# A change to a kernel

A Trainium2 kernel in Tile. Each change is traced through the code before it is run; then its result is given, and at the end why.

## The inputs

The reference program's inputs, by name, type and shape:

~~~text
x: float32 [64, 64, 512]
cond_1024: float32 [64, 256]
L0_cond_W3: float32 [256, 512]
L0_cond_b3: float32 [512]
L0_cond_W2: float32 [512, 512]
L0_cond_b2: float32 [512]
L0_ffn_W_base: float32 [512, 512]
L0_ffn_b_base: float32 [512]
L0_ffn_A_s: float32 [512, 16]
L0_ffn_B_s: float32 [16, 512]
L0_ffn_A_r: float32 [6, 512, 16]
L0_ffn_B_r: float32 [6, 16, 512]
L0_ffn_W_router: float32 [512, 6]
L0_ffn_b_router: float32 [6]
~~~

## The kernel

This version passes the check below.

~~~python
from contextlib import ExitStack
import concourse.bass as bass
import concourse.tile as tile
from concourse import mybir
from concourse.bass import ts
from concourse.masks import make_identity
from concourse._compat import with_exitstack
F32 = mybir.dt.float32
AF = mybir.ActivationFunctionType
ALU = mybir.AluOpType
AX = mybir.AxisListType
PSUM = bass.MemoryType.PSUM
P = 128
B, N, D, Q = 64, 64, 512, 256
E, R, TOP_K = 6, 16, 2
T = B * N
TB = 512
NB = T // (2 * TB)
BB = 2 * TB // N
NH = N // 2
NS = TB // P
NC = D // P
KH = NC // 2
DH = D // 2
NQ = Q // P
G = E + 1
GR = G * R
HC = GR + E
@with_exitstack
def adaln_ffn(ctx: ExitStack, tc: tile.TileContext, xa, x0, x1, head, w3, w2, wb, a, bcat, br, outT):
    nc = tc.nc
    const = ctx.enter_context(tc.tile_pool(name="const", bufs=1))
    xpool = ctx.enter_context(tc.tile_pool(name="x", bufs=3))
    vpool = ctx.enter_context(tc.tile_pool(name="v", bufs=2))
    mid = ctx.enter_context(tc.tile_pool(name="mid", bufs=1))
    tmp = ctx.enter_context(tc.tile_pool(name="tmp", bufs=2))
    tmp1 = ctx.enter_context(tc.tile_pool(name="tmp1", bufs=1))
    small = ctx.enter_context(tc.tile_pool(name="small", bufs=1))
    ps_p = ctx.enter_context(tc.tile_pool(name="ps_p", bufs=6, space=PSUM))
    ps_h = ctx.enter_context(tc.tile_pool(name="ps_h", bufs=1, space=PSUM))
    outTv = outT.rearrange("k c h p t -> p c k h t")
    xs, vs, ss = {}, {}, {}
    def load_x(k):
        xs[k] = xpool.tile([P, NC, 2, TB], F32, tag="x", name=f"x_{k}")
        for c in range(NC):
            nc.sync.dma_start(xs[k][:, c].rearrange("p h t -> p (h t)"), x1[k - 1, c])
    def first_rows(c):
        return xs[0][:, c].rearrange("p (g h n) -> p g h n", g=2 if c else 4, h=2)
    def rows(k, f, h):
        return first_rows(f)[:, :, h] if k == 0 else split(xs[k][:, f, h])
    def split(t, g=2):
        return t.rearrange("p (g n) -> p g n", g=g)
    def loaded(src, shape, name):
        t = const.tile(shape, F32, tag=name, name=name)
        nc.sync.dma_start(t, src)
        return t
    def load_weight(src, name):
        t = const.tile([P, NC, D], F32, tag=name, name=name)
        for c in range(NC):
            nc.sync.dma_start(t[:, c, :], src[ts(c, P), :])
        return t
    NH0 = NQ * B + 3 * NC
    head_sb = const.tile([P, NH0 + NQ * P], F32, tag="head_sb", name="head_sb")
    cond_sb = head_sb[:, : NQ * B].rearrange("p (c b) -> p c b", c=NQ)
    b3_sb, b2_sb, bb_sb = (head_sb[:, NQ * B + n * NC : NQ * B + (n + 1) * NC] for n in range(3))
    w3_sb = const.tile([P, NC - 1, NQ, P], F32, tag="w3_sb", name="w3_sb")
    w3_of = [head_sb[:, NH0:].rearrange("p (c f) -> p c f", c=NQ)] + [w3_sb[:, f] for f in range(NC - 1)]
    w2_sb = const.tile([P, NC, D], F32, tag="w2_sb", name="w2_sb")
    xs[0] = xpool.tile([P, NC, 2 * TB], F32, tag="x", name="x_0")
    ones = nc.const_aps.tensor(1.0, (P, TB), mybir.dt.bfloat16)
    scratch = const.tile([P, 1], F32, tag="scratch", name="scratch")
    def load_x0(c, g):
        nc.sync.dma_start(xs[0][:, c, ts(g, TB)], x0[2 * c + g - 1])
    def load_xa(n):
        nc.sync.dma_start(xs[0][:, 0, ts(n, TB // 2)], xa[n])
    def load_w2(c):
        nc.sync.dma_start(w2_sb[:, c, :], w2[ts(c, P), :])
    nc.sync.dma_start(head_sb, head)
    nc.scalar.activation(scratch, ones[:, :1], AF.Relu)
    load_xa(0)
    load_w2(0)
    load_xa(1)
    nc.sync.dma_start(w3_sb, w3)
    for c in range(1, NC):
        load_x0(c, 0)
        load_w2(c)
        load_x0(c - 1, 1)
    load_x0(NC - 1, 1)
    a_sb = loaded(a, [P, NC, HC], "a_sb")
    br_sb = loaded(br.partition_broadcast(P), [P, E], "br_sb")
    wb_sb = load_weight(wb, "wb_sb")
    bcat_sb = loaded(bcat, [GR, D], "bcat_sb")
    load_x(1)
    load_x(2)
    ident = const.tile([P, P], F32, tag="ident", name="ident")
    make_identity(nc, ident)
    tri = const.tile([P, E, E], F32, tag="tri", name="tri")
    nc.gpsimd.memset(tri, 0.0)
    for e in range(1, E):
        nc.gpsimd.memset(tri[:, e, :e], 1.0)
    def weight_sums(w, name):
        b11, b12 = w[:, :KH, :DH], w[:, :KH, DH:]
        b21, b22 = w[:, KH:, :DH], w[:, KH:, DH:]
        t = [const.tile([P, KH, DH], F32, tag=f"{name}_{i}", name=f"{name}_{i}") for i in range(4)]
        steps = [
            lambda: nc.vector.tensor_tensor(t[0], b12, b11, ALU.subtract),
            lambda: nc.vector.tensor_tensor(t[1], b22, t[0], ALU.subtract),
            lambda: nc.vector.tensor_tensor(t[2], b22, b12, ALU.subtract),
            lambda: nc.vector.tensor_tensor(t[3], b21, t[1], ALU.subtract),
        ]
        return {1: b11, 2: b21, 3: b22, 4: t[3], 5: t[0], 6: t[1], 7: t[2]}, steps
    def product(ps, i, j, w, s, start=True):
        for c in range(KH):
            nc.tensor.matmul(
                ps, w[i][:, c, ts(j, P)], s[i][:, c, :], start=start and c == 0, stop=c == KH - 1,
                skip_group_check=True,
            )
    q_sb = const.tile([P, NC, B], F32, tag="q_sb", name="q_sb")
    def idle(n):
        p = ps_p.tile([P, TB], F32, tag="pp", name="idle")
        for _ in range(n):
            nc.tensor.matmul(p, ones[:, :P], ones, start=True, stop=True)
    def embed(fs, name):
        pq = ps_h.tile([P, len(fs), B], F32, tag="ph", name=name)
        for n, f in enumerate(fs):
            for c in range(NQ):
                nc.tensor.matmul(
                    pq[:, n], w3_of[f][:, c], cond_sb[:, c, :], start=(c == 0), stop=(c == NQ - 1)
                )
        for n, f in enumerate(fs):
            nc.scalar.activation(q_sb[:, f, :], pq[:, n], AF.Relu, bias=b3_sb[:, f : f + 1])
    def modulate(k):
        vs[k] = v = vpool.tile([P, NC, 2, TB], F32, tag="v", name=f"v_{k}")
        vsum = small.tile([P, NC, BB], F32, tag="vsum", name=f"vsum_{k}")
        nq = small.tile([P, NC, BB], F32, tag="nq", name=f"nq_{k}")
        def sums(c):
            xc = xs[k][:, c].rearrange("p h (b n) -> p b h n", n=NH)
            q = q_sb[:, c, ts(k, BB)]
            nc.vector.tensor_scalar(nq[:, c], q, float(N), None, ALU.mult)
            nc.vector.tensor_reduce(vsum[:, c, :], xc, AX.XY, ALU.add)
            nc.vector.tensor_tensor(vsum[:, c, :], vsum[:, c, :], q, ALU.mult)
        def batches(c, lo, hi):
            for b in range(lo, hi):
                nc.scalar.activation(
                    v[:, c, :, ts(b, NH)], xs[k][:, c, :, ts(b, NH)], AF.Identity,
                    bias=vsum[:, c, b : b + 1], scale=nq[:, c, b : b + 1],
                )
        n = BB // 4
        parts = [(c, lo) for c in range(NC) for lo in range(0, BB, n)]
        steps = [lambda: sums(0)]
        for m, (c, lo) in enumerate(parts):
            if lo == 0 and c + 1 < NC:
                steps.append(lambda c=c, lo=lo: (sums(c + 1), batches(c, lo, lo + n)))
            else:
                steps.append(lambda c=c, lo=lo: batches(c, lo, lo + n))
        return steps
    def batches_of(c, lo, hi):
        x = first_rows(c)
        n = BB // x.shape[1]
        x = x[:, lo // n, :, lo % n * NH : (lo % n + hi - lo) * NH]
        return x.rearrange("p h (b n) -> p h b n", n=NH)
    def batch_sums(vsum, c, lo, hi):
        n = min(hi - lo, BB // first_rows(c).shape[1])
        for b in range(lo, hi, n):
            xc = batches_of(c, b, b + n).rearrange("p h b n -> p b h n")
            nc.vector.tensor_reduce(vsum[:, c, b : b + n], xc, AX.XY, ALU.add)
    def modulate_group(v, vsum, c, lo, hi):
        nb = hi - lo
        batch_sums(vsum, c, lo, hi)
        xc = batches_of(c, lo, hi)
        vc = v[:, c, :, lo * NH : hi * NH].rearrange("p h (b n) -> p h b n", n=NH)
        sc = vsum[:, c, lo:hi]
        for h in range(2):
            nc.vector.scalar_tensor_tensor(
                vc[:, h], xc[:, h], float(N), sc.unsqueeze(2).to_broadcast([P, nb, NH]), ALU.mult, ALU.add
            )
        q = q_sb[:, c, lo:hi].unsqueeze(1).unsqueeze(3).to_broadcast([P, 2, nb, NH])
        nc.vector.tensor_tensor(vc, vc, q, ALU.mult)
    def modulate_scalar(v, vsum, nq, c, lo, hi):
        batch_sums(vsum, c, lo, hi)
        nc.vector.tensor_scalar(nq[:, c, lo:hi], q_sb[:, c, lo:hi], float(N), None, ALU.mult)
        nc.vector.tensor_tensor(vsum[:, c, lo:hi], vsum[:, c, lo:hi], q_sb[:, c, lo:hi], ALU.mult)
        for b in range(lo, hi):
            nc.scalar.activation(
                v[:, c, :, ts(b, NH)], batches_of(c, b, b + 1)[:, :, 0], AF.Identity,
                bias=vsum[:, c, b : b + 1], scale=nq[:, c, b : b + 1],
            )
    def row_sums(a, name, cols=slice(0, TB)):
        a11, a12, a21, a22 = a[:, :KH, 0, cols], a[:, KH:, 0, cols], a[:, :KH, 1, cols], a[:, KH:, 1, cols]
        s = [mid.tile([P, KH, TB], F32, tag=f"{name}{i}", name=f"{name}{i}")[:, :, cols] for i in range(4)]
        steps = [
            lambda: nc.vector.tensor_tensor(s[0], a21, a22, ALU.add),
            lambda: nc.vector.tensor_tensor(s[1], s[0], a11, ALU.subtract),
            lambda: nc.vector.tensor_tensor(s[2], a11, a21, ALU.subtract),
            lambda: nc.vector.tensor_tensor(s[3], a12, s[1], ALU.subtract),
        ]
        return {1: a11, 2: a12, 3: s[3], 4: a22, 5: s[0], 6: s[1], 7: s[2]}, steps
    behind = []
    def fill(n):
        for _ in range(min(n, len(behind))):
            behind.pop(0)()
    def prepare(k):
        behind.extend(modulate(k))
        ss[k], steps = row_sums(vs[k], "s")
        behind.extend(steps)
    def relu(y, f, h, src, cols=slice(0, TB)):
        nc.scalar.activation(y[:, f, h, cols], src, AF.Relu, bias=b2_sb[:, f : f + 1])
    def first_mixed(y):
        vs[0] = v = vpool.tile([P, NC, 2, TB], F32, tag="v", name="v_0")
        vsum = small.tile([P, NC, BB], F32, tag="vsum", name="vsum_0")
        nq = small.tile([P, NC, BB], F32, tag="nq", name="nq_0")
        half, cols = BB // 2, BB // 2 * NH
        other = slice(cols, TB)
        s, s_steps = row_sums(v, "s", other)
        def part(p, c, f, lo, hi):
            nc.tensor.matmul(
                p[:, :, lo * NH : hi * NH], w2_sb[:, c, ts(f, P)], v[:, c, :, lo * NH : hi * NH],
                start=(c == 0 and lo == 0), stop=(c == NC - 1), skip_group_check=True,
            )
        def without_sums(c):
            for j in range(KH):
                nc.tensor.matmul(
                    px[j], w2_sb[:, c, ts(j, P)], v[:, c, 0, other], start=(c == 0), stop=(c % KH == KH - 1),
                    skip_group_check=True,
                )
            if c == KH - 1:
                for j in range(KH):
                    nc.scalar.copy(p1[j], px[j])
        idle(8)
        embed([0], "pq0")
        idle(2)
        p0 = [ps_p.tile([P, 2, cols], F32, tag="pp", name=f"py_{f}") for f in range(NC)]
        px = [ps_p.tile([P, cols], F32, tag="pp", name=f"yx_0_{j}") for j in range(KH)]
        p1 = [mid.tile([P, cols], F32, tag=f"p1_{j}", name=f"p1_0_{j}") for j in range(KH)]
        for c in range(NC):
            pieces = ((0, half // 2), (half // 2, half)) if c == 0 else ((0, half),)
            for lo, hi in pieces:
                modulate_group(v, vsum, c, lo, hi)
                for f in range(NC):
                    part(p0[f], c, f, lo, hi)
                if c == 0 and lo == 0:
                    embed(range(1, NC), "pq")
            if c > 0:
                modulate_scalar(v, vsum, nq, c - 1, half, BB)
            if c == NC - 1:
                modulate_scalar(v, vsum, nq, c, half, BB)
            if c > 1:
                without_sums(c - 2)
        for f in range(NC):
            nc.scalar.activation(y[:, f, :, :cols], p0[f], AF.Relu, bias=b2_sb[:, f : f + 1])
        for c in range(NC - 2, NC):
            without_sums(c)
        for step in t2_steps + s_steps:
            step()
        behind.extend(tb_steps)
        prepare(1)
        fill(1)
        for j in range(KH):
            relu(y, j, 0, px[j], other)
        for j in range(KH):
            f1, f2 = j, KH + j
            bank = lambda n: ps_p.tile([P, cols], F32, tag="pp", name=f"y{n}_0_{j}")
            temp = lambda n: tmp.tile([P, TB], F32, tag=n, name=f"{n}_0_{j}")[:, :cols]
            py, pw, pz = bank("y"), bank("w"), bank("z")
            u, r, r1, r2 = temp("u"), temp("u22"), temp("u21"), temp("u12")
            product(py, 6, j, t2, s)
            nc.vector.tensor_tensor(u, py, p1[j], ALU.add)
            product(pw, 5, j, t2, s)
            nc.vector.tensor_tensor(r, pw, u, ALU.add)
            product(pz, 7, j, t2, s)
            nc.vector.tensor_tensor(r, pz, r, ALU.add)
            relu(y, f2, 1, r, other)
            fill(1)
            product(pw, 3, j, t2, s, start=False)
            nc.vector.tensor_tensor(r2, pw, u, ALU.add)
            relu(y, f2, 0, r2, other)
            fill(1)
            product(pz, 4, j, t2, s, start=False)
            nc.vector.tensor_tensor(r1, pz, u, ALU.add)
            relu(y, f1, 1, r1, other)
            fill(1)
    def first_seven(k, y):
        s = ss[k]
        if k + 1 < NB:
            prepare(k + 1)
        for j in range(KH):
            f1, f2 = j, KH + j
            bank = lambda n: ps_p.tile([P, TB], F32, tag="pp", name=f"y{n}_{k}_{j}")
            temp = lambda n, pool=tmp: pool.tile([P, TB], F32, tag=n, name=f"{n}_{k}_{j}")
            px, py, pw, pz = bank("x"), bank("y"), bank("w"), bank("z")
            p1, u, r, r1, r2 = temp("p1", tmp1), temp("u"), temp("u22"), temp("u21"), temp("u12")
            product(px, 1, j, t2, s)
            nc.scalar.copy(p1, px)
            product(py, 6, j, t2, s)
            nc.vector.tensor_tensor(u, py, p1, ALU.add)
            fill(1)
            product(pw, 5, j, t2, s)
            nc.vector.tensor_tensor(r, pw, u, ALU.add)
            fill(1)
            product(pz, 7, j, t2, s)
            nc.vector.tensor_tensor(r, pz, r, ALU.add)
            relu(y, f2, 1, r)
            fill(2)
            product(px, 2, j, t2, s, start=False)
            relu(y, f1, 0, px)
            product(pw, 3, j, t2, s, start=False)
            nc.vector.tensor_tensor(r2, pw, u, ALU.add)
            relu(y, f2, 0, r2)
            fill(1)
            product(pz, 4, j, t2, s, start=False)
            nc.vector.tensor_tensor(r1, pz, u, ALU.add)
            relu(y, f1, 1, r1)
            fill(1)
    w = const.tile([P, 2 * NS, G], F32, tag="w", name="w")
    nc.gpsimd.memset(w[:, :, 0:1], 1.0)
    def gate(k, ph):
        shape = [P, 2 * NS, E]
        lg = small.tile(shape, F32, tag="lg", name=f"lg_{k}")
        nc.vector.tensor_tensor(
            lg, ph[:, :, GR:HC], br_sb.unsqueeze(1).to_broadcast(shape), ALU.add
        )
        mx = small.tile([P, 2 * NS], F32, tag="mx", name=f"mx_{k}")
        nc.vector.tensor_reduce(mx, lg, AX.X, ALU.max)
        nc.vector.tensor_tensor(lg, lg, mx.unsqueeze(2).to_broadcast(shape), ALU.subtract)
        g = small.tile(shape, F32, tag="g", name=f"g_{k}")
        nc.scalar.activation(g, lg, AF.Exp)
        sm = small.tile([P, 2 * NS], F32, tag="sm", name=f"sm_{k}")
        nc.vector.tensor_reduce(sm, g, AX.X, ALU.add)
        rs = small.tile([P, 2 * NS], F32, tag="rs", name=f"rs_{k}")
        nc.vector.reciprocal(rs, sm)
        nc.vector.tensor_tensor(g, g, rs.unsqueeze(2).to_broadcast(shape), ALU.mult)
        pair = [P, 2 * NS, E, E]
        gj = g.unsqueeze(2).to_broadcast(pair)
        ge = g.unsqueeze(3).to_broadcast(pair)
        gt = small.tile(pair, F32, tag="gt", name=f"gt_{k}")
        eq = small.tile(pair, F32, tag="eq", name=f"eq_{k}")
        nc.vector.tensor_tensor(eq, gj, ge, ALU.is_equal)
        nc.vector.tensor_tensor(gt, gj, ge, ALU.is_gt)
        nc.vector.tensor_tensor(eq, eq, tri.unsqueeze(1).to_broadcast(pair), ALU.mult)
        nc.vector.tensor_tensor(gt, gt, eq, ALU.add)
        rank = small.tile(shape, F32, tag="rank", name=f"rank_{k}")
        nc.vector.tensor_reduce(rank, gt, AX.X, ALU.add)
        nc.vector.scalar_tensor_tensor(w[:, :, 1:G], rank, float(TOP_K), g, ALU.is_lt, ALU.mult)
    def second(k, y, ph):
        sy = sys_[k]
        ps, p1s, us, us22, us21, us12 = {}, {}, {}, {}, {}, {}
        def prod(i, j, name, start=True):
            if start:
                ps[name, j] = ps_p.tile([P, TB], F32, tag="pp", name=f"o{name}_{k}_{j}")
            product(ps[name, j], i, j, tb, sy, start=start)
        def temp(n, j, pool=tmp):
            return pool.tile([P, TB], F32, tag=n, name=f"o{n}_{k}_{j}")
        def copy_p1(j):
            p1s[j] = temp("p1", j, tmp1)
            nc.scalar.copy(p1s[j], ps["x", j])
        def add_u(j):
            us[j] = temp("u", j)
            nc.vector.tensor_tensor(us[j], ps["y", j], p1s[j], ALU.add)
            us22[j], us21[j], us12[j] = temp("u22", j), temp("u21", j), temp("u12", j)
            for t, f, h in ((us22, KH + j, 1), (us21, j, 1), (us12, KH + j, 0)):
                x = rows(k, f, h)
                nc.gpsimd.tensor_tensor(split(t[j], x.shape[1]), split(us[j], x.shape[1]), x, ALU.add)
        def add_r(j):
            nc.vector.tensor_tensor(us22[j], ps["z", j], us22[j], ALU.add)
        def routed(name, j, f, hw):
            nc.tensor.matmul(
                ps[name, j], bcat_sb[:, ts(f, P)], hw, start=False, stop=True, skip_group_check=True
            )
        def finish(f, h, p, add):
            g = add.shape[1]
            nc.vector.scalar_tensor_tensor(add, split(p, g), bb_sb[:, f : f + 1], add, ALU.add, ALU.add)
            nc.sync.dma_start(split(outTv[:, f, k, h], g), add)
        def part(p, cols, i, start):
            for c in range(KH):
                nc.tensor.matmul(
                    p[:, cols], tb[i][:, c, ts(1, P)], sy[i][:, c, cols], start=start and c == 0, stop=False,
                    skip_group_check=True,
                )
        def last_routed(p, cols, hw):
            nc.tensor.matmul(
                p[:, cols], bcat_sb[:, ts(KH + 1, P)], hw[:GR, cols], start=False, stop=True,
                skip_group_check=True,
            )
        def leave(p, cols, h, add, queue):
            f = KH + 1
            nc.vector.scalar_tensor_tensor(
                add[:, cols], p[:, cols], bb_sb[:, f : f + 1], add[:, cols], ALU.add, ALU.add
            )
            queue.dma_start(outTv[:, f, k, h, cols], add[:, cols])
        left = [9]
        def share():
            fill(-(-len(behind) // left[0]))
            left[0] -= 1
        gate(k, ph)
        prod(1, 0, "x")
        copy_p1(0)
        prod(6, 0, "y")
        add_u(0)
        hw = small.tile([P, 2 * NS, GR], F32, tag="hw", name=f"hw_{k}")
        nc.vector.tensor_tensor(
            hw.rearrange("p s (g r) -> p s g r", r=R),
            ph[:, :, :GR].rearrange("p s (g r) -> p s g r", r=R),
            w.unsqueeze(3).to_broadcast([P, 2 * NS, G, R]),
            ALU.mult,
        )
        share()
        prod(7, 0, "z")
        prod(2, 0, "x", start=False)
        add_r(0)
        prod(1, 1, "x")
        copy_p1(1)
        share()
        prod(4, 0, "z", start=False)
        prod(6, 1, "y")
        add_u(1)
        share()
        prod(7, 1, "z")
        pt = ps_h.tile([P, 2 * NS, P], F32, tag="ph", name=f"pt_{k}")
        hwT = small.tile([P, 2, TB], F32, tag="hwT", name=f"hwT_{k}")
        for s in range(2 * NS):
            nc.tensor.transpose(pt[:GR, s, :], hw[:, s, :], ident)
        for h in range(2):
            nc.scalar.copy(hwT[:GR, h], pt[:GR, ts(h, NS)].rearrange("p s t -> p (s t)"))
        hwd = small.tile([P, TB], F32, tag="hwd", name=f"hwd_{k}")
        nc.gpsimd.tensor_tensor(hwd[:GR], hwT[:GR, 0], hwT[:GR, 1], ALU.subtract)
        prod(5, 0, "w")
        add_r(1)
        share()
        routed("x", 0, 0, hwT[:GR, 0])
        finish(0, 0, ps["x", 0], rows(k, 0, 0))
        routed("z", 0, 0, hwT[:GR, 1])
        finish(0, 1, ps["z", 0], split(us21[0]))
        routed("w", 0, KH, hwT[:GR, 1])
        finish(KH, 1, ps["w", 0], split(us22[0]))
        share()
        if k < NB - 1:
            prod(5, 1, "w")
            routed("w", 1, KH + 1, hwT[:GR, 1])
            finish(KH + 1, 1, ps["w", 1], split(us22[1]))
        else:
            last = [(ps_p.tile([P, TB], F32, tag="pp", name=f"last_{lo}"), slice(lo, hi), queue)
                    for lo, hi, queue in ((0, 3 * P, nc.sync), (3 * P, TB, nc.scalar))]
            for p, cols, queue in last:
                part(p, cols, 5, True)
                last_routed(p, cols, hwT[:, 1])
                leave(p, cols, 1, us22[1], queue)
        share()
        prod(2, 1, "x", start=False)
        routed("x", 1, 1, hwT[:GR, 0])
        finish(1, 0, ps["x", 1], rows(k, 1, 0))
        share()
        prod(4, 1, "z", start=False)
        routed("z", 1, 1, hwT[:GR, 1])
        finish(1, 1, ps["z", 1], split(us21[1]))
        share()
        prod(3, 0, "w", start=False)
        routed("w", 0, KH, hwd[:GR])
        finish(KH, 0, ps["w", 0], split(us12[0]))
        share()
        if k < NB - 1:
            prod(3, 1, "w", start=False)
            routed("w", 1, KH + 1, hwd[:GR])
            finish(KH + 1, 0, ps["w", 1], split(us12[1]))
            return
        for p, cols, queue in last:
            part(p, cols, 3, False)
            last_routed(p, cols, hwd)
            leave(p, cols, 0, us12[1], queue)
    sys_ = {}
    t2, t2_steps = weight_sums(w2_sb, "t2")
    tb, tb_steps = weight_sums(wb_sb, "tb")
    for k in range(NB):
        y = mid.tile([P, NC, 2, TB], F32, tag="y", name=f"y_{k}")
        if k == 0:
            first_mixed(y)
        else:
            first_seven(k, y)
        ph = ps_h.tile([P, 2 * NS, P], F32, tag="ph", name=f"ph_{k}")
        for h, s in ((0, 0), (0, 1), (1, 0), (1, 1), (0, 2), (0, 3), (1, 2), (1, 3)):
            for c in range(NC):
                nc.tensor.matmul(
                    ph[:, h * NS + s, :HC], y[:, c, h, ts(s, P)], a_sb[:, c, :],
                    start=(c == 0), stop=(c == NC - 1),
                )
        sys_[k], steps = row_sums(y, "sy")
        for step in steps:
            step()
        if k == 0:
            fill(4)
        second(k, y, ph)
        if k + 3 < NB:
            load_x(k + 3)
def kernel(**inputs):
    import numpy as np
    import concourse.bacc as bacc
    from concourse.bass_utils import run_bass_kernel_spmd
    i = {n: np.asarray(v) for n, v in inputs.items()}
    chunked = lambda b: b.reshape(NC, P).T
    a = np.concatenate(
        [i["L0_ffn_A_s"], i["L0_ffn_A_r"].transpose(1, 0, 2).reshape(D, E * R), i["L0_ffn_W_router"]], axis=1
    )
    w3 = i["L0_cond_W3"].reshape(NQ, P, NC, P).transpose(1, 2, 0, 3)
    grouped = lambda g: i["x"][:BB].reshape(g, BB // g, 2, NH, D).transpose(4, 0, 2, 1, 3).reshape(NC, P, 2 * TB)
    xa = grouped(4)[0, :, :TB].reshape(P, 2, TB // 2).transpose(1, 0, 2)
    first = np.concatenate([grouped(4)[:1], grouped(2)[1:]])
    rest = i["x"][BB:].reshape(NB - 1, BB, 2, NH, D).transpose(4, 0, 2, 1, 3).reshape(D, -1)
    host = {
        "xa": xa,
        "x0": first.reshape(NC, P, 2, TB).transpose(0, 2, 1, 3).reshape(2 * NC, P, TB)[1:],
        "x1": rest.reshape(NC, P, NB - 1, 2 * TB).transpose(2, 0, 1, 3),
        "head": np.concatenate(
            [i["cond_1024"].T.reshape(NQ, P, B).transpose(1, 0, 2).reshape(P, NQ * B)]
            + [chunked(i[n]) for n in ("L0_cond_b3", "L0_cond_b2", "L0_ffn_b_base")]
            + [w3[:, 0].reshape(P, NQ * P)], axis=1
        ),
        "w3": w3[:, 1:],
        "w2": i["L0_cond_W2"],
        "wb": i["L0_ffn_W_base"],
        "a": a.reshape(NC, P, HC).transpose(1, 0, 2),
        "bcat": np.concatenate([i["L0_ffn_B_s"], i["L0_ffn_B_r"].reshape(E * R, D)], axis=0),
        "br": i["L0_ffn_b_router"],
    }
    nc = bacc.Bacc("TRN2", target_bir_lowering=False, num_devices=1)
    arrays, args = {}, []
    for name, v in host.items():
        v = np.ascontiguousarray(v)
        arrays[f"in_{name}_dram"] = v
        args.append(
            nc.dram_tensor(f"in_{name}_dram", v.shape, mybir.dt.from_np(v.dtype), kind="ExternalInput").ap()
        )
    args.append(nc.dram_tensor("out_dram", (NB, NC, 2, P, TB), F32, kind="ExternalOutput").ap())
    with tile.TileContext(nc) as tc, tc.manual_schedule():
        adaln_ffn(tc, *args)
    r = run_bass_kernel_spmd(nc, [arrays], core_ids=[0])
    out = r.results[0]["out_dram"].reshape(NB, NC, 2, P, BB, NH).transpose(0, 4, 2, 5, 1, 3)
    return np.ascontiguousarray(out).reshape(B, N, D)
~~~

## The check

Each version is built for the chip and then run in the instruction-level simulator with its race detector on. The run must end, and the outputs must be finite and agree with the reference within bounds. A version can fail by a data race, a semaphore race, a deadlock, NaN or inf, wrong values, a read of memory that it has not written, or a refusal by the build. The simulator fills memory that was never written with NaN and refuses most reads of bytes that still belong to an earlier tile. Tile gives a tile its slot at its first write; tiles of one tag take their slots in the order in which the code first writes them, while other ready work may be reordered; a deadlock over slots is found when the kernel is built.

## Change 1, to the kernel above

~~~diff
--- before.py
+++ after.py
@@ -33,7 +33,7 @@
     xpool = ctx.enter_context(tc.tile_pool(name="x", bufs=3))
     vpool = ctx.enter_context(tc.tile_pool(name="v", bufs=2))
     mid = ctx.enter_context(tc.tile_pool(name="mid", bufs=1))
-    tmp = ctx.enter_context(tc.tile_pool(name="tmp", bufs=2))
+    tmp = ctx.enter_context(tc.tile_pool(name="tmp", bufs=1))
     tmp1 = ctx.enter_context(tc.tile_pool(name="tmp1", bufs=1))
     small = ctx.enter_context(tc.tile_pool(name="small", bufs=1))
     ps_p = ctx.enter_context(tc.tile_pool(name="ps_p", bufs=6, space=PSUM))
@@ -101,14 +101,15 @@
     def weight_sums(w, name):
         b11, b12 = w[:, :KH, :DH], w[:, :KH, DH:]
         b21, b22 = w[:, KH:, :DH], w[:, KH:, DH:]
-        t = [const.tile([P, KH, DH], F32, tag=f"{name}_{i}", name=f"{name}_{i}") for i in range(4)]
+        all_t = const.tile([P, 4, KH, DH], F32, tag=name, name=name)
+        t = [all_t[:, i] for i in range(4)]
         steps = [
             lambda: nc.vector.tensor_tensor(t[0], b12, b11, ALU.subtract),
             lambda: nc.vector.tensor_tensor(t[1], b22, t[0], ALU.subtract),
             lambda: nc.vector.tensor_tensor(t[2], b22, b12, ALU.subtract),
             lambda: nc.vector.tensor_tensor(t[3], b21, t[1], ALU.subtract),
         ]
-        return {1: b11, 2: b21, 3: b22, 4: t[3], 5: t[0], 6: t[1], 7: t[2]}, steps
+        return {1: b11, 2: b21, 3: b22, 4: t[3], 5: t[0], 6: t[1], 7: t[2], "sums": all_t}, steps
     def product(ps, i, j, w, s, start=True):
         for c in range(KH):
             nc.tensor.matmul(
@@ -187,14 +188,17 @@
             )
     def row_sums(a, name, cols=slice(0, TB)):
         a11, a12, a21, a22 = a[:, :KH, 0, cols], a[:, KH:, 0, cols], a[:, :KH, 1, cols], a[:, KH:, 1, cols]
-        s = [mid.tile([P, KH, TB], F32, tag=f"{name}{i}", name=f"{name}{i}")[:, :, cols] for i in range(4)]
+        all_s = mid.tile([P, 4, KH, TB], F32, tag=name, name=name)
+        s = [all_s[:, i, :, cols] for i in range(4)]
         steps = [
             lambda: nc.vector.tensor_tensor(s[0], a21, a22, ALU.add),
             lambda: nc.vector.tensor_tensor(s[1], s[0], a11, ALU.subtract),
             lambda: nc.vector.tensor_tensor(s[2], a11, a21, ALU.subtract),
             lambda: nc.vector.tensor_tensor(s[3], a12, s[1], ALU.subtract),
         ]
-        return {1: a11, 2: a12, 3: s[3], 4: a22, 5: s[0], 6: s[1], 7: s[2]}, steps
+        return {1: a11, 2: a12, 3: s[3], 4: a22, 5: s[0], 6: s[1], 7: s[2], "sums": all_s}, steps
+    def temps(name):
+        return {n: tmp.tile([P, KH, TB], F32, tag=n, name=f"{n}_{name}") for n in ("u", "u22", "u21", "u12")}
     behind = []
     def fill(n):
         for _ in range(min(n, len(behind))):
@@ -203,6 +207,65 @@
         behind.extend(modulate(k))
         ss[k], steps = row_sums(vs[k], "s")
         behind.extend(steps)
+        if k == NB - 1:
+            prepare_inner(k)
+    def prepare_inner(k):
+        vectors = nc.vector.tensor_tensor
+        t_flat = xpool.tile([P, NC, 2, TB], F32, tag="x", name="inner_t").rearrange("p c h t -> p (c h t)")
+        at = {i: n for n, i in enumerate((5, 6, 7, 4, 1, 2, 3))}
+        inner_t = t_flat[:, : 4 * 7 * P].rearrange("p (n o m) -> p n o m", n=4, o=7)
+        def t_of(o, n):
+            w, a = t2[o], at[o]
+            b = {1: w[:, 0, :P], 2: w[:, 1, :P], 3: w[:, 1, P:]}
+            return b[n] if n in b else inner_t[:, {5: 0, 6: 1, 7: 2, 4: 3}[n], a]
+        w_low = w2_sb.rearrange("p (o k) m -> p o k m", k=KH)
+        groups = ((slice(0, 4), lambda c, m: t2["sums"][:, :, c, ts(m, P)]),
+                  (slice(4, 6), lambda c, m: w_low[:, :, c, ts(m, P)]),
+                  (slice(6, 7), lambda c, m: t2[3][:, c, ts(m, P)].unsqueeze(1)))
+        t_steps = []
+        for o, b in groups:
+            t = [inner_t[:, n, o] for n in range(4)]
+            t_steps += [
+                lambda t=t, b=b: vectors(t[0], b(0, 1), b(0, 0), ALU.subtract),
+                lambda t=t, b=b: vectors(t[1], b(1, 1), t[0], ALU.subtract),
+                lambda t=t, b=b: vectors(t[2], b(1, 1), b(0, 1), ALU.subtract),
+                lambda t=t, b=b: vectors(t[3], b(1, 0), t[1], ALU.subtract),
+            ]
+        for n, step in enumerate(t_steps):
+            m, other = 2 + n, behind[2 + n]
+            behind[m] = lambda step=step, other=other: (other(), step())
+        R2 = TB // 2
+        s = {}
+        def places():
+            s["sums"] = vpool.tile([P, NC, 2, TB], F32, tag="v", name="inner_s").rearrange(
+                "p c h t -> p (c h t)").rearrange("p (n o t) -> p n o t", n=4, o=4)
+            s["low"] = const.tile([P, NC, D], F32, tag="w2_sb", name="inner_s_low").rearrange(
+                "p c d -> p (c d)").rearrange("p (n o t) -> p n o t", n=4, o=2)
+            rest = const.tile([P, 4, KH, DH], F32, tag="t2", name="inner_s_rest").rearrange("p n k d -> p (n k d)")
+            s["one"] = rest[:, : 4 * R2].rearrange("p (n o t) -> p n o t", n=4, o=1)
+            s["e3"] = rest[:, 4 * R2 :].rearrange("p (j t) -> p j t", j=KH)
+        v_low = vs[k].rearrange("p (o k) h t -> p o k h t", k=KH)
+        sources = (("low", lambda c, r: v_low[:, :, c, 0, ts(r, R2)]),
+                   ("sums", lambda c, r: ss[k]["sums"][:, :, c, ts(r, R2)]),
+                   ("one", lambda c, r: ss[k][4][:, c, ts(r, R2)].unsqueeze(1)))
+        s_steps = [places]
+        for g, a in sources:
+            s_steps += [
+                lambda g=g, a=a: vectors(s[g][:, 0], a(0, 1), a(1, 1), ALU.add),
+                lambda g=g, a=a: vectors(s[g][:, 1], s[g][:, 0], a(0, 0), ALU.subtract),
+                lambda g=g, a=a: vectors(s[g][:, 2], a(0, 0), a(0, 1), ALU.subtract),
+                lambda g=g, a=a: vectors(s[g][:, 3], a(1, 0), s[g][:, 1], ALU.subtract),
+            ]
+        behind.extend(s_steps)
+        where = {1: ("low", 0), 2: ("low", 1), 4: ("one", 0), 5: ("sums", 0), 6: ("sums", 1), 7: ("sums", 2), 3: ("sums", 3)}
+        def s_of(o, n):
+            a = ss[k][o]
+            direct = {1: a[:, 0, :R2], 2: a[:, 1, :R2], 4: a[:, 1, R2:]}
+            if n in direct:
+                return direct[n]
+            g, i = where[o]
+            return s[g][:, {5: 0, 6: 1, 7: 2, 3: 3}[n], i]
+        inner.update(t=t_of, s=s_of, e3=lambda: s["e3"])
     def relu(y, f, h, src, cols=slice(0, TB)):
         nc.scalar.activation(y[:, f, h, cols], src, AF.Relu, bias=b2_sb[:, f : f + 1])
     def first_mixed(y):
@@ -257,10 +320,11 @@
         fill(1)
         for j in range(KH):
             relu(y, j, 0, px[j], other)
+        pairs = temps("0")
         for j in range(KH):
             f1, f2 = j, KH + j
             bank = lambda n: ps_p.tile([P, cols], F32, tag="pp", name=f"y{n}_0_{j}")
-            temp = lambda n: tmp.tile([P, TB], F32, tag=n, name=f"{n}_0_{j}")[:, :cols]
+            temp = lambda n: pairs[n][:, j, :cols]
             py, pw, pz = bank("y"), bank("w"), bank("z")
             u, r, r1, r2 = temp("u"), temp("u22"), temp("u21"), temp("u12")
             product(py, 6, j, t2, s)
@@ -281,14 +345,15 @@
             fill(1)
     def first_seven(k, y):
         s = ss[k]
-        if k + 1 < NB:
-            prepare(k + 1)
+        prepare(k + 1)
+        pairs = temps(k)
         for j in range(KH):
             f1, f2 = j, KH + j
             bank = lambda n: ps_p.tile([P, TB], F32, tag="pp", name=f"y{n}_{k}_{j}")
-            temp = lambda n, pool=tmp: pool.tile([P, TB], F32, tag=n, name=f"{n}_{k}_{j}")
+            temp = lambda n: pairs[n][:, j]
             px, py, pw, pz = bank("x"), bank("y"), bank("w"), bank("z")
-            p1, u, r, r1, r2 = temp("p1", tmp1), temp("u"), temp("u22"), temp("u21"), temp("u12")
+            p1 = tmp1.tile([P, TB], F32, tag="p1", name=f"p1_{k}_{j}")
+            u, r, r1, r2 = temp("u"), temp("u22"), temp("u21"), temp("u12")
             product(px, 1, j, t2, s)
             nc.scalar.copy(p1, px)
             product(py, 6, j, t2, s)
@@ -311,6 +376,129 @@
             nc.vector.tensor_tensor(r1, pz, u, ALU.add)
             relu(y, f1, 1, r1)
             fill(1)
+    def first_inner(k, y):
+        order = (1, 5, 6, 7, 2, 3, 4)
+        pairs, e3 = temps(k), inner["e3"]()
+        p1, p5, u, v7 = (pairs[n] for n in ("u", "u22", "u21", "u12"))
+        plus = {1: None, 5: None, 6: p1, 7: u, 2: p1, 3: e3, 4: v7}
+        out = {1: p1, 5: p5, 6: u, 7: v7, 2: p1, 3: e3, 4: v7}
+        lo, hi = slice(0, TB // 2), slice(TB // 2, TB)
+        bank = {}
+        add = lambda o, a, b: nc.vector.tensor_tensor(o, a, b, ALU.add)
+        def open_banks(t):
+            for n in "ab":
+                bank[n, t] = ps_p.tile([P, TB], F32, tag="pp", name=f"i{n}_{t}")
+        def q(n, t):
+            o = order[t]
+            b, cols = {1: ("a", lo), 2: ("a", lo), 5: ("a", hi), 3: ("a", hi), 6: ("b", lo), 7: ("b", hi), 4: ("b", hi)}[n]
+            nc.tensor.matmul(
+                bank[b, t][:, cols], inner["t"](o, n), inner["s"](o, n), start=n == 1, stop=True,
+                skip_group_check=True,
+            )
+        def seed_y(t):
+            nc.scalar.copy(bank["b", t][:, lo], bank["a", t][:, lo])
+        def seed_z(t):
+            nc.scalar.copy(bank["b", t][:, hi], bank["b", t][:, lo])
+        def take_w5(t):
+            o = order[t]
+            r, w5 = out[o][:, 1, hi], bank["a", t][:, hi]
+            if plus[o] is None:
+                nc.scalar.copy(r, w5)
+            else:
+                add(r, w5, plus[o][:, 1, hi])
+        def take_u(t):
+            o = order[t]
+            c, y = out[o][:, 1, lo], bank["b", t][:, lo]
+            if plus[o] is None:
+                nc.scalar.copy(c, y)
+            else:
+                add(c, y, plus[o][:, 1, lo])
+        def take_22(t):
+            r = out[order[t]][:, 1, hi]
+            add(r, bank["b", t][:, hi], r)
+        def take_1(t):
+            o = order[t]
+            a, c, e = bank["a", t], out[o], plus[o]
+            if e is c:
+                add(c[:, :, lo], a.rearrange("p (j t) -> p j t", j=KH), c[:, :, lo])
+                return
+            if e is None:
+                nc.scalar.copy(c[:, 0, lo], a[:, lo])
+            else:
+                add(c[:, 0, lo], a[:, lo], e[:, 0, lo])
+            add(c[:, 1, lo], a[:, hi], c[:, 1, lo])
+        def take_21(t):
+            o = order[t]
+            c, z, e = out[o][:, 0, hi], bank["b", t][:, hi], plus[o]
+            if e is None:
+                nc.scalar.copy(c, z)
+            else:
+                add(c, z, e[:, 0, hi])
+        def relus(c, f, h, cols=slice(0, TB), js=range(KH)):
+            for j in js:
+                relu(y, f + j, h, c[:, j, cols], cols)
+        open_banks(0)
+        open_banks(1)
+        for t in range(2):
+            q(1, t)
+            q(5, t)
+            seed_y(t)
+            take_w5(t)
+        q(2, 0)
+        q(6, 0)
+        take_u(0)
+        seed_z(0)
+        q(3, 0)
+        q(6, 1)
+        take_u(1)
+        seed_z(1)
+        q(7, 0)
+        take_22(0)
+        q(2, 1)
+        for t in range(2, 7):
+            open_banks(t)
+            take_1(t - 2)
+            q(1, t)
+            q(5, t)
+            seed_y(t)
+            q(4, t - 2)
+            take_21(t - 2)
+            q(7, t - 1)
+            take_22(t - 1)
+            if t > 2:
+                take_u(t - 1)
+            take_w5(t)
+            q(3, t - 1)
+            q(6, t)
+            seed_z(t)
+            if t > 2:
+                q(2, t - 1)
+            if order[t - 2] == 6:
+                for cols in (hi, lo):
+                    nc.gpsimd.tensor_tensor(e3[:, :, cols], u[:, :, cols], p5[:, :, cols], ALU.add)
+            if order[t - 2] == 7:
+                for cols in (lo, hi):
+                    nc.gpsimd.tensor_tensor(p5[:, :, cols], v7[:, :, cols], p5[:, :, cols], ALU.add)
+            if order[t - 2] == 2:
+                relus(p1, 0, 0)
+        take_1(5)
+        relus(e3, KH, 0, lo)
+        q(4, 5)
+        take_21(5)
+        relus(e3, KH, 0, hi)
+        q(7, 6)
+        take_22(6)
+        take_u(6)
+        relus(p5, KH, 1)
+        q(3, 6)
+        q(2, 6)
+        take_1(6)
+        relus(v7, 0, 1, lo)
+        def rest():
+            q(4, 6)
+            take_21(6)
+            relus(v7, 0, 1, hi)
+        return rest
     w = const.tile([P, 2 * NS, G], F32, tag="w", name="w")
     nc.gpsimd.memset(w[:, :, 0:1], 1.0)
     def gate(k, ph):
@@ -348,10 +536,11 @@
             if start:
                 ps[name, j] = ps_p.tile([P, TB], F32, tag="pp", name=f"o{name}_{k}_{j}")
             product(ps[name, j], i, j, tb, sy, start=start)
-        def temp(n, j, pool=tmp):
-            return pool.tile([P, TB], F32, tag=n, name=f"o{n}_{k}_{j}")
+        pairs = temps(f"o{k}")
+        def temp(n, j):
+            return pairs[n][:, j]
         def copy_p1(j):
-            p1s[j] = temp("p1", j, tmp1)
+            p1s[j] = tmp1.tile([P, TB], F32, tag="p1", name=f"op1_{k}_{j}")
             nc.scalar.copy(p1s[j], ps["x", j])
         def add_u(j):
             us[j] = temp("u", j)
@@ -466,17 +655,23 @@
             part(p, cols, 3, False)
             last_routed(p, cols, hwd)
             leave(p, cols, 0, us12[1], queue)
-    sys_ = {}
+    sys_, inner = {}, {}
     t2, t2_steps = weight_sums(w2_sb, "t2")
     tb, tb_steps = weight_sums(wb_sb, "tb")
     for k in range(NB):
         y = mid.tile([P, NC, 2, TB], F32, tag="y", name=f"y_{k}")
         if k == 0:
             first_mixed(y)
+        elif k < NB - 1:
+            first_seven(k, y)
         else:
-            first_seven(k, y)
+            rest = first_inner(k, y)
         ph = ps_h.tile([P, 2 * NS, P], F32, tag="ph", name=f"ph_{k}")
-        for h, s in ((0, 0), (0, 1), (1, 0), (1, 1), (0, 2), (0, 3), (1, 2), (1, 3)):
+        inner_last = k == NB - 1
+        for n, (h, s) in enumerate(((0, 0), (0, 1), (0, 2), (0, 3), (1, 0), (1, 1), (1, 2), (1, 3)) if inner_last
+                     else ((0, 0), (0, 1), (1, 0), (1, 1), (0, 2), (0, 3), (1, 2), (1, 3))):
+            if inner_last and n == 2:
+                rest()
             for c in range(NC):
                 nc.tensor.matmul(
                     ph[:, h * NS + s, :HC], y[:, c, h, ts(s, P)], a_sb[:, c, :],
~~~

### Trace

1. Hunks in order.
- `tmp` goes from bufs=2 to bufs=1.
- `weight_sums` puts its four sums in one const tile, tag `t2` or `tb`, and exports it as "sums".
- `row_sums` does the same in `mid`, tags `s` and `sy`.
- `temps` makes [P, KH, TB] tiles for tags u, u22, u21, u12.
- `prepare` calls the new `prepare_inner` at k = NB-1. It takes an `x` tile, a `v` tile, and second tiles of const tags `w2_sb` and `t2`.
- `first_mixed` and `first_seven` use the paired temps.
- `first_inner` is new: 49 matmuls in `pp` banks, seeds by ScalarE, sums by VectorE and GpSimd.
- `second` uses the paired temps.
- The main loop calls `first_inner` at k = 3 and reorders the `ph` matmuls there.

2. Constants: T = 4096, so NB = 4096 / 1024 = 4; BB = 16, NC = 4, KH = 2, DH = 256.

3. Space. Old `tmp`: 4 tags x 2 x 2048 B = 16384 B. New: 4 tags x 1 x 4096 B = 16384 B. Old t2 sums: 4 x 2048 B; new: one tile of 8192 B. `s`: 4 x 4096 B against 16384 B. The second tiles reuse existing tags at equal size: `inner_s_low` is 8192 B like `w2_sb`, and `inner_s_rest` is 8192 B like `t2`. There is no growth.

4. Paired temps at bufs=1. In `first_mixed`, `pairs` has j = 0 and j = 1 halves, all read by relu before `second(0)` writes `uo0`. In `second`, the last readers are the output DMAs of us22, us21 and us12, which depend on nothing in the next block. The next block's first temp write waits on them and nothing returns to it. That costs time only.

5. Timing of `behind` at k = 2. `first_seven(2)` calls `prepare(3)`. `modulate(3)` gives 1 + 16 = 17 steps and `row_sums` gives 4, so 21. `prepare_inner(3)` wraps entries 2 to 13 with the 12 t_steps and appends 1 + 12 = 13, total 34. The queue is empty beforehand, since the ninth `share()` of the previous block drains it.
`first_seven(2)` fills 1+1+2+1+1 = 6 per j, 12 in all. `second(2)` then sees 22: the first share takes ceil(22/9) = 3, the second ceil(19/8) = 3, the third ceil(16/7) = 3, leaving 13. The fourth starts exactly with `places`, and goes on to the "low" sums. So all s_steps are issued before `first_inner(3)`.

6. Is the `x` slot for `inner_t` free? x_0, x_1 and x_2 fill three slots; x_3 takes x_0's after `second(0)`. `inner_t` takes x_1's, whose last users are the finishes of `second(1)`. Its first write is entry 2 of `behind` in `first_seven(2)`, after those in program order. x_1's accessors wait on nothing later, so this closes.

7. Is the `v` slot for `inner_s` free? v_0 to v_3 alternate over two slots, so `inner_s` takes v_2's. v_2 is read by `first_seven(2)` products and by its row sums, all issued before share 4. vs[3] sits in the other slot. It closes.

8. Is the const slot `w2_sb` free for `inner_s_low`? The first write is `vectors(s[g][:, 0], a(0, 1), a(1, 1), ALU.add)` with g = "low", in share 4 of `second(2)`. The tag has one slot, held by the original `w2_sb` until every accessor of it is done. Who still reads it later?
`t_of` says `w, a = t2[o], at[o]` and `b = {1: w[:, 0, :P], 2: w[:, 1, :P], 3: w[:, 1, P:]}`, then `return b[n] if n in b else inner_t[...]`. For o = 1, 2, 3, `t2[o]` is b11, b21, b22, each a view of `w2_sb`. For n = 1, 2, 3 the matmul therefore reads `w2_sb` directly.

9. Are those blocks copied somewhere instead? `inner_t` holds only the four differences per outer product (n = 0..3 for inner 5, 6, 7, 4): `t[0]` to `t[3]` of each group. No step copies the direct blocks. The direct reads remain.

10. First trip of `first_inner(3)`, t = 0, o = 1. `q(1, 0)` reads `w2_sb` chunk 0, columns 0:128, against `a[:, 0, :R2]` of v_3. `q(5, 0)` reads `inner_t` and `s_of(1, 5)`, which is `s["low"][:, 0, 0]`, a view of `inner_s_low`. `q(2, 0)` and `q(3, 0)` read `w2_sb` again. A middle trip, t = 4, o = 2: `q(1, 4)` reads `w2_sb`. With o = 3 (t = 5), `q(2, 5)` and `q(3, 5)` read it too.
So the release of `w2_sb` needs the matmul `q(2, 0)` to finish. On TensorE, matmuls start and complete in program order, and `q(2, 0)` follows `q(5, 0)`. `q(5, 0)` needs the "low" sum. That sum needs the slot, hence the release.

11. The cycle is: write of `inner_s_low` -> release of `w2_sb` -> `q(2, 0)` -> `q(5, 0)` -> write of `inner_s_low`. Could reordering undo it? `q(5, 5)` for o = 3 needs sums too, and the later seeds and adds chain from it. Even with the sum delayed past `second(2)`, every late `w2_sb` reader would have to run before any "low" matmul, against PE order. `q(7, 0)` and the rest sit among them. Also, in VectorE's order, the sum precedes `finish` work of `second(2)`.

12. Tag `t2` has the same trouble: `inner_s_rest` wants the slot of the t2 sums tile. Yet `t_of` for o = 4 to 7 with n = 1, 2, 3 reads `t2[4..7]`, views of that tile. `q(1, 1)` with o = 5 is one such reader, and `q(5, 6)` with o = 4 reads `s["one"]` in `inner_s_rest`, while `q(2, 6)` after it reads the t2 tile. A second cycle.

13. Remaining places. Bank seeds in `first_inner` rely on has_written bits: `seed_y` writes by ScalarE, then `q(6)` adds with start false. The PSUM page of the Trainium skill says ScalarE writes leave the bits alone, so earlier full-width matmuls leave them set. Plausible, with banks a and b separate. Operand shapes fit: group 1 of t_steps is [P, 4, 128] on both sides, "low" sums are [P, 2, 256]. VectorE adds take one PSUM operand each; GpSimd adds touch only SBUF.

14. Weighing: steps 10 and 12 hold on every schedule and are met when slots are allocated, before any run. The values and bit questions come later. The forecast is that the build finds a deadlock over the `w2_sb` slot, and the `t2` slot behind it. The smaller doubt is that the reuse would surface as a read of another tile's bytes, if the old tile were taken as released before its late readers.

Verdict before the run: it deadlocks (chance of passing: 4 in 100).

### Result

The version deadlocked.

~~~text
DeadlockException: Deadlock detected!
Tile inner_s_low_1162 (needed by I-1164, InstTensorTensor from kernel.py::254) is waiting for a slot of tag 'w2_sb' of pool 'const' (bufs=1); all of that tag's slots are held by w2_sb_86.
If the tiles on a line above must be live at the same time, raise bufs= for their tag or give some of them another tag.
  line 727, in kernel: with tile.TileContext(nc) as tc, tc.manual_schedule():
~~~

## Trying a fix

Steps 8 to 11 found it: I-1164 writes inner_s_low_1162, which waits for w2_sb_86, still read by later matmuls. Step 12 names the same slip at tag `t2`. Both new tiles, 16384 B together, need one slot that nothing in `first_inner` reads: that of x_2, after its last finish.

~~~diff
--- before.py
+++ after.py
@@ -240,12 +240,11 @@
             s["sums"] = vpool.tile([P, NC, 2, TB], F32, tag="v", name="inner_s").rearrange(
                 "p c h t -> p (c h t)").rearrange("p (n o t) -> p n o t", n=4, o=4)
-            s["low"] = const.tile([P, NC, D], F32, tag="w2_sb", name="inner_s_low").rearrange(
-                "p c d -> p (c d)").rearrange("p (n o t) -> p n o t", n=4, o=2)
-            rest = const.tile([P, 4, KH, DH], F32, tag="t2", name="inner_s_rest").rearrange("p n k d -> p (n k d)")
-            s["one"] = rest[:, : 4 * R2].rearrange("p (n o t) -> p n o t", n=4, o=1)
-            s["e3"] = rest[:, 4 * R2 :].rearrange("p (j t) -> p j t", j=KH)
+            rest = xpool.tile([P, NC, 2, TB], F32, tag="x", name="inner_s_rest").rearrange("p c h t -> p (c h t)")
+            s["low"] = rest[:, : 8 * R2].rearrange("p (n o t) -> p n o t", n=4, o=2)
+            s["one"] = rest[:, 8 * R2 : 12 * R2].rearrange("p (n o t) -> p n o t", n=4, o=1)
+            s["e3"] = rest[:, 12 * R2 :].rearrange("p (j t) -> p j t", j=KH)
         v_low = vs[k].rearrange("p (o k) h t -> p o k h t", k=KH)
-        sources = (("low", lambda c, r: v_low[:, :, c, 0, ts(r, R2)]),
-                   ("sums", lambda c, r: ss[k]["sums"][:, :, c, ts(r, R2)]),
+        sources = (("sums", lambda c, r: ss[k]["sums"][:, :, c, ts(r, R2)]),
+                   ("low", lambda c, r: v_low[:, :, c, 0, ts(r, R2)]),
                    ("one", lambda c, r: ss[k][4][:, c, ts(r, R2)].unsqueeze(1)))
         s_steps = [places]
@@ -257,5 +256,6 @@
                 lambda g=g, a=a: vectors(s[g][:, 3], a(1, 0), s[g][:, 1], ALU.subtract),
             ]
-        behind.extend(s_steps)
+        behind.extend(s_steps[:5])
+        inner["late"] = s_steps[5:]
         where = {1: ("low", 0), 2: ("low", 1), 4: ("one", 0), 5: ("sums", 0), 6: ("sums", 1), 7: ("sums", 2), 3: ("sums", 3)}
         def s_of(o, n):
@@ -638,4 +638,6 @@
         routed("x", 1, 1, hwT[:GR, 0])
         finish(1, 0, ps["x", 1], rows(k, 1, 0))
+        if k == NB - 2:
+            behind.extend(inner["late"])
         share()
         prod(4, 1, "z", start=False)
~~~

The eight late steps now follow the last use of x_2 in the code, and the three shares left take 4, 4 and 3 entries, so the queue is drained before `first_inner`. `w2_sb` and `t2` get no second tile, and no pool grows. The main doubt is what the deadlock hid: the b banks have no start matmul and rely on written-bits from earlier full-width products. The recounted order of sums holds, so passing is more likely than not. Chance of passing: 80 in 100.

The patched version passed the check.

The pass confirms that the build orders this program and the values hold; the patched version was not run on a chip. It cures both slot cycles, since neither `w2_sb` nor `t2` is allocated twice. The price is an added wait: the "low" and "one" sums are issued later and wait for the output DMA of `finish(1, 0, ...)` in `second(2)`. Tag `sy` is free in `first_inner` too. No hunk was tested alone.

## Why change 1 failed

The deciding rule is in the message: a tile waits for a slot of its tag while the holder is live. The wait cannot end, whichever way the matmuls are ordered among themselves. `q(3, 0)` reads `w2_sb` and adds onto the columns that `take_w5(0)` copies out first, and that copy needs `q(5, 0)`, which reads the "low" sums. Over `t2`, `q(3, 6)`, `take_w5(6)` and `q(5, 6)` close the same ring through the "one" sums. Before the change `w2_sb` and the tags `t2_0` to `t2_3` had one tile each, so no later tile waited for their readers.

On a chip. The build stops while the instructions are being ordered, so no program exists and nothing reaches a chip.

The trace in hindsight. The forecast before the first run was right. Steps 8 to 11 decided it, and the message confirms the tile, tag and holder.

Step 4 is false where it says "The next block's first temp write waits on them", meaning the output DMAs: in `first_seven` that write is `u`, whose slot was last read by the GpSimd adds in `add_u`. The same goes for `first_inner`, whose first temp write is `take_w5(0)` into `p1`, which has tag `u`; the writes that wait on the output DMAs are the later ones in `u22`, `u21` and `u12`. Step 4 is also false where it says the temps of `first_mixed` are "all read by relu": `u` is read only by the VectorE adds. The recounts of steps 2, 3 and 5 agree: 34, 12, 22 and 13.

Step 12's second cycle, over `t2`, is in the printed code but unnamed by the message, and not run alone; the patched version lacks it. The patched version keeps the seeding under `seed_y` that step 13 doubts over the has_written bits; the simulator accepts it.

To carry over. When a late tile reuses the tag of a bufs=1 constant, list every view of that constant, including those returned through dictionaries such as `t2[o]`, and check that the last read stands before the new tile's first write and does not depend on it.
